# A change to a kernel

A Trainium2 kernel in raw Bass. Each change is traced through the code before it is run; then its result is given, and at the end why.

## The inputs

From the reference program:

~~~python
kernel_name = 'mk_adaln_d1_jaxref_r4_69b49a'
~~~

The reference program's inputs, by name, type and shape:

~~~text
L0_attn_out: float32 [4, 2048, 256]
L0_attn_Ww: float32 [256, 256]
L0_attn_Wr: float32 [256, 256]
L0_attn_decay: float32 [4]
L0_attn_log_alpha: float32 [4]
L0_ffn_w1_w: float32 [1024, 256]
L0_ffn_w1_s: float32 [1024]
L0_ffn_w2_w: float32 [1024, 256]
L0_ffn_w2_s: float32 [1024]
L0_ffn_h1_w: float32 [1024, 1024]
L0_ffn_h1_s: float32 [1024]
L0_ffn_h2_w: float32 [1024, 1024]
L0_ffn_h2_s: float32 [1024]
L0_ffn_w3_w: float32 [256, 1024]
L0_ffn_w3_s: float32 [256]
L0_c: float32 [4, 256]
L0_wmod: float32 [256, 1536]
~~~

## The kernel

This version passes the check below. Parts that the changes do not touch are left out, as marked.

~~~python
from contextlib import ExitStack
import numpy as np
import concourse.bass as bass
from concourse import mybir
F32 = mybir.dt.float32
F32R = mybir.dt.float32r
I32 = mybir.dt.int32
U16 = mybir.dt.uint16
ACT = mybir.ActivationFunctionType
ALU = mybir.AluOpType
AX = mybir.AxisListType
P = 128
B, T, D = 4, 2048, 256
H, DH, C = 4, 64, 64
HID = 1024
KT = D // P
HK = HID // P
NB = B // 2
NP = NB * (H // 2)
STEPS = T // C
TOK = NB * P
HB = C // 2
SB = 8
FS = SB - 1
FS_ROWS = {1: (7, 6), 2: (5, 4), 3: (3, 2, 1)}
# ... lines 26 to 31 stand in the diff
BLK_H2 = BLK_H1 + HK * HK
BLK_W3 = BLK_H2 + HK * HK
BLOCKS = BLK_W3 + HK * KT
SLOT = 8
SLOTS = BLOCKS // SLOT
UNIT_SLOTS = 2
CO_E, CO_DIST, CO_ID = 0, 1, 2
# ... lines 39 to 72 left out
def adaln_block(nc, x, wts, wv, wr, wmod, cT, scales, s3, decay, const, out):
    with ExitStack() as ctx:
        def sb(name, shape, dt=F32, c=ctx):
            return c.enter_context(nc.sbuf_tensor(name, [P] + list(shape), dt))
        def sem(name):
            return ctx.enter_context(nc.semaphore(name))
        def sems(name, n):
            return [sem(f"{name}{i}") for i in range(n)]
        main(nc, ctx, sb, sem, sems, x, wts, wv, wr, wmod, cT, scales, s3, decay, const, out)
def main(nc, ctx, sb, sem, sems, x, wts, wv, wr, wmod, cT, scales, s3, decay, const, out):
    pow_dram = nc.dram_tensor("decay_powers", (H, P), F32, kind="Internal").ap()
    duo = [ctx.enter_context(nc.psum_tensor(f"duo{i}", [P, 2, 512], F32)) for i in range(2)]
    solo = [ctx.enter_context(nc.psum_tensor(f"solo{i}", [P, 512], F32)) for i in range(2)]
    mlp = [ctx.enter_context(nc.psum_tensor(f"mlp{i}", [P, 512], F32)) for i in range(2)]
# ... lines 87 to 89 left out
    wv_sb = sb("wv_sb", [KT, D])
# ... lines 91 to 104 left out
    state = sb("state", [NP, 2, DH])
    rT = [sb(f"rT{i}", [NP, 2, C + 1]) for i in range(2)]
# ... lines 107 to 133 left out
    x_in, x_next = sem("x_in"), sem("x_next")
    decay_in, first_in, const_in, c_in, small_in = sem("decay_in"), sem("first_in"), sem("const_in"), sem("c_in"), sem("small_in")
    wmod_in, hi_in = sems("wmod_in", 2), sems("hi_in", SLOTS // UNIT_SLOTS)
    exp_ready, gamma_ready, pow_ready = sem("exp_ready"), sem("gamma_ready"), sem("pow_ready")
    pow_turned, pow_row, pow_out, pow_in, pow_full = sem("pow_turned"), sem("pow_row"), sem("pow_out"), sem("pow_in"), sem("pow_full")
    gate_done, gates_wide = sem("gate_done"), sem("gates_wide")
    rounded, checked, flag_col, flag_row, flag_set = sems("rounded", 2), sem("checked"), sem("flag_col"), sem("flag_row"), sem("flag_set")
    spread_done, mod_full, gates_spread, col_full = (sem(k) for k in (
        "spread_done", "mod_full", "gates_spread", "col_full"))
    shift_ready, gates_ready, cols_ready, near_tables, tables_ready, heads_ready, wr_ready = (sem(k) for k in (
        "shift_ready", "gates_ready", "cols_ready", "near_tables", "tables_ready", "heads_ready", "wr_ready"))
    pool_done, cleared, warm_set = sem("pool_done"), sem("cleared"), sem("warm_set")
    ident = con[:, CO_ID:CO_ID + P]
    st1 = sb("st1", [NB, 6])
    mv1 = sb("mv1", [NB, 2])
    ve1 = sb("ve1", [NB])
    rstd1 = sb("rstd1", [NB])
    h = sb("h", [NB, D])
    r = sb("r", [NB, D])
    ss = sb("ss", [NB * H])
# ... lines 154 to 166 stand in the diff
    sub_term = sb("sub_term", [2 * NP, SB])
    step_and_inv = sb("step_and_inv", [2, 2 * NP, HB])
    step_n, first_inv_t = (step_and_inv[:, i] for i in range(2))
    inv = sb("inv", [2 * NP, HB])
    diag = sb("diag", [2 * NP, C])
# ... lines 172 to 177 left out
    x1 = [sb(f"x1_{i}", [NB, D]) for i in range(2)]
# ... lines 179 to 182 left out
    xn2 = sb("xn2", [NB, D])
# ... lines 184 to 186 left out
    y = sb("y", [NB, D])
    unused = sb("unused", [1])
    w_full = sb("w_full", [SLOT, P])
    ln1_stats, ln1_mv, ln1_ve, ln1_rstd = sem("ln1_stats"), sem("ln1_mv"), sem("ln1_ve"), sem("ln1_rstd")
    h_mid, h_ready, sq_ready, ss_ready = sem("h_mid"), sem("h_ready"), sem("sq_ready"), sem("ss_ready")
    ss_floor, rinv_ready, r_ready, gah_ready, base_ready = (sem(k) for k in (
        "ss_floor", "rinv_ready", "r_ready", "gah_ready", "base_ready"))
# ... lines 194 to 199 stand in the diff
    low_ready, rows_ready, term_ready, sub_ready = sem("low_ready"), sem("rows_ready"), sem("term_ready"), sem("sub_ready")
    inv_ready, inv_t_ready, inv_moved, diag_ready = sem("inv_ready"), sem("inv_t_ready"), sem("inv_moved"), sem("diag_ready")
    step_full, step_ready, square_turned, square_ready = (sem(k) for k in (
        "step_full", "step_ready", "square_turned", "square_ready"))
    first_full, first_ready, rest_full = sem("first_full"), sem("first_ready"), sem("rest_full")
    mi_full, mi_ready, own_full, own_ready = sem("mi_full"), sem("mi_ready"), sem("own_full"), sem("own_ready")
    pred_full, inter_full, u_ready, vn_full, vn_ready, ds_full, state_ready = (sem(k) for k in (
        "pred_full", "inter_full", "u_ready", "vn_full", "vn_ready", "ds_full", "state_ready"))
    state_decayed = sem("state_decayed")
    o_state_ready, oT_ready, ao_full, ao_scaled, x1_ready = sem("o_state_ready"), sem("oT_ready"), sem("ao_full"), sem("ao_scaled"), sem("x1_ready")
    ln2_stats, ln2_mv, ln2_ve, ln2_rstd, xn2_ready = (sem(k) for k in (
        "ln2_stats", "ln2_mv", "ln2_ve", "ln2_rstd", "xn2_ready"))
    h2T_full, h2_ready, xh_ready, xl_ready = sem("h2T_full"), sem("h2_ready"), sem("xh_ready"), sem("xl_ready")
    l_full, l_act, l_ready = sems("l_full", 3), sems("l_act", 3), sems("l_ready", 3)
    prod_ready, l1_hi = sem("prod_ready"), sem("l1_hi")
    y_full, y_mid, y_ready = sems("y_full", NB), sems("y_mid", NB), sem("y_ready")
    y_out = sem("y_out")
    y_last = sems("y_last", NB)
    w_in = sem("w_in")
    y_half = sems("y_half", NB)
    layers = [(name, m, 0) for name in ("l1", "l2", "l3") for m in range(HK)]
    late = [("l3", m, 0) for m in range(HK)]
    def listed(first, columns, between):
        items = list(first)
# ... lines 224 to 246 stand in the diff
        ("intra", 0), ("fs", 0), ("fs", 1), ("fs", 2), ("fs", 3), ("expand", 0), ("far", 0), ("stats", 0, 1), ("check", 2), ("n", 1),
        ("warm", WARM_LINK), ("n", 2), ("warm", WARM_LINK), ("n", 3), ("heads", 1), ("warm", WARM_LINK), ("norm", 0, 1), ("round", 0), ("square", 0, 1), ("length", 0, 1),
        ("solve", 0), ("check", 3), ("unit", 0, 1), ("wr", 0), ("keys", 0), ("solve", 1), ("start", 0, 1), ("check", 4), ("round", 1), ("residual", 0), ("state", 0),
        ("gram", 1, 1), ("rg", 0, 1), ("intra", 0, 1), ("check", 5), ("fs", 0, 1), ("attn_out", 0), ("values", 0, 1), ("pred", 0, 1), ("warm_end", WARM_FLAG))]
    opening = [(*item, 0) for item in (
        ("norm2", 0), ("turn", 0), ("fs", 1), ("flag", 0), ("u", 0), ("flag", 1), ("ln2", 0), ("ln2", 1), ("parts", 0), ("residual", 0),
        ("round", 2), ("silu", 0))]
    second = listed([], layers[:2 * HK], {
        ("l1", 0): [("fs", 2, 0)],
        ("l1", 2): [("fs", 3, 0)],
        ("l1", 4): [("expand", 0, 0), ("far", 0, 0)],
        ("l1", 7): [("n", 1, 0), ("stats", 0, 1)],
        ("l2", 0): [("round", 3, 0), ("n", 2, 0), ("norm", 0, 1)],
# ... lines 260 to 265 left out
        ("l2", 7): [("round", 10, 0), ("values", 0, 1), ("norm2", 0, 1), ("gram", 0, 1), ("intra", 0, 1), ("residual", 0, 1)],
    })
    third = listed([], late + layers[:2 * HK], {
        ("l3", 0): [("round", 11, 0), ("fs", 0, 0)],
        ("l3", 1): [("round", 12, 0), ("pred", 0, 0), ("turn", 0, 0), ("u", 0, 0), ("fs", 1, 0)],
        ("l3", 2): [("round", 13, 0), ("fs", 2, 0)],
        ("l3", 3): [("fs", 3, 0)],
        ("l3", 4): [("ln2", 0, 0), ("expand", 0, 0), ("stats", 0, 1)],
        ("l3", 5): [("ln2", 1, 0)],
        ("l3", 6): [("n", 1, 0), ("far", 0, 0), ("norm", 0, 1), ("residual", 0, 1), ("square", 0, 1)],
        ("l3", 7): [("parts", 0, 0), ("silu", 0, 0), ("length", 0, 1), ("n", 2, 0), ("y", 0, 0), ("unit", 0, 1), ("y", 1, 0), ("n", 3, 0)],
        ("l1", 0): [("start", 0, 1)],
        ("l1", 2): [("gram", 0, 1), ("intra", 0, 1)],
# ... lines 279 to 288 stand in the diff
        return words.bitcast(U16).rearrange("p (n two) -> p two n", two=2)[:, 0, :]
    def walk(part, n, g, items):
        for name, k, ahead in items:
            a = n + ahead
            if isinstance(n, int):
                if (name, k, ahead) in late or name == "y":
                    happens = 2 <= n <= STEPS + 1
                elif name in ("l1", "l2", "norm2", "turn", "ln2", "parts", "silu"):
                    happens = 1 <= n <= STEPS
                else:
                    happens = a < STEPS
# ... lines 300 to 304 left out
    def begun(n, items):
        if items is mixed:
            return min(n + 2, STEPS) if isinstance(n, int) else n + 2
        return 3 if items is third else n + 1
# ... lines 309 to 311 left out
    def run(eng, step):
        step(1, 1, second)
        step(2, 0, third)
        passes = (STEPS - 5) // PASS
        with nc.Fori(0, passes, engines=(eng.engine,), hint_back_edge=True) as i:
            for j in range(PASS):
                step(PASS * i + 3 + j, (3 + j) % 2, mixed)
        for n in range(3 + PASS * passes, STEPS + 2):
            step(n, n % 2, mixed)
    def after(eng, semaphore, value):
        if not isinstance(value, int) or value > 0:
            eng.wait_ge(semaphore, value)
# ... lines 324 to 329 stand in the diff
        return y if second_one(a) else xin
    def h_of(a):
        return x1[1] if second_one(a) else h
    def turned_h(a):
        return mlp[0][:] if second_one(a) else duo[0][:, 0, :]
# ... lines 335 to 337 left out
        bank = mlp[e] if second_one(a) else duo[1][:, e, :]
        return bank[:, 0:NP * (C + 1)].rearrange("p (q n) -> p q n", n=C + 1)
    gated = [mlp[0], mlp[1], solo[0]]
    def nth(n, k):
        return HK * n - (HK - 1 - k)
# ... lines 343 to 350 left out
    unit = {key[:2]: u for u, key in enumerate(layers)} | {("y", b): 3 * HK + 2 * b for b in range(NB)}
    def units_done(m, u):
        return UNITS * m - (UNITS - 1 - u)
    def store_last(eng, c):
        for b in range(NB):
            eng.wait_ge(y_last[b], 1)
            eng.dma_start(tokens(out, c, STEPS - 1)[:, b:b + 1, :], y[half(c), b:b + 1, :]).then_inc(y_out, 16)
    with nc.Block() as block:
        @block.sync
        def _(sp):
# ... lines 361 to 364 left out
            def load_layers(m):
                for k in range(HK):
                    if k == 0:
                        after(sp, y_full[NB - 1], m - 1)
                    else:
                        sp.wait_ge(l_full[0], nth(m, k - 1))
                    load([(KT * i, w + KT * k, KT) for i, w in enumerate((BLK_W1, BLK_W2))])
                for k in range(HK):
                    if k == 0:
                        sp.wait_ge(l_full[0], nth(m, HK - 1))
                    else:
                        sp.wait_ge(l_full[1], nth(m, k - 1))
                    load([(0, BLK_H1 + HK * k, HK)])
            def load_late(m):
                for k in range(HK):
                    if k == 0:
                        sp.wait_ge(l_full[1], nth(m, HK - 1))
                    else:
                        sp.wait_ge(l_full[2], nth(m, k - 1))
                    load([(0, BLK_H2 + HK * k, HK)])
            def load_last(m):
                for k in range(NB):
                    if k == 0:
                        sp.wait_ge(l_full[2], nth(m, HK - 1))
# ... lines 389 to 393 left out
            def program(general):
                run(sp, lambda *args: step(general, *args))
# ... lines 396 to 401 left out
                sp.wait_ge(keys_in, 64 * (n + 1))
                for c in range(2):
                    sp.dma_start(last[C * c:C * c + 1], r[C * c + C - 1:C * c + C]).then_inc(last_in, 16)
            def move_inverse(a):
# ... lines 406 to 411 stand in the diff
            def attention(a, p):
                sp.wait_ge(base_ready, a + 1)
                if not isinstance(a, int) or a + 1 < STEPS:
                    load_tokens(a + 1)
                sp.wait_ge(r_ready, a + 1)
                keys(p)
# ... lines 418 to 429 stand in the diff
                        move_inverse(n + 1)
                    if not whole and n == STEPS + 1:
                        store_last(sp, 0)
                    else:
                        sp.wait_ge(y_ready, n - 1)
                        for c in range(2):
                            sp.dma_start(tokens(out, c, n - 2), y[half(c)]).then_inc(y_out, 16)
                if general and (whole or n <= STEPS):
# ... lines 438 to 443 stand in the diff
            sp.dma_start(con[:, CO_FIRST:CO_N], const[:, CO_FIRST:CO_N]).then_inc(const_in, 16)
            sp.wait_ge(wmod_in[1], 16)
            for i in range(SLOTS // UNIT_SLOTS):
                if i >= 2:
# ... lines 448 to 455 left out
                if i == 4:
                    sp.wait_ge(cleared, 1)
                    sp.wait_ge(r_ready, 1)
# ... lines 459 to 463 left out
            sp.wait_ge(r_ready, 2)
# ... lines 465 to 472 left out
            sp.wait_ge(y_out, 32 * (STEPS + 1))
        @block.gpsimd
        def _(pool):
            def rsqrt(dst, src, done):
                pool.tensor_tensor(dst[:], src[:], minus_half[:, 0:src.shape[1]], ALU.pow).then_inc(done, 1)
            def stats(a):
                pool.wait_ge(ln1_ve, a + 1)
                rsqrt(rstd1, ve1, ln1_rstd)
            def length(a):
# ... lines 482 to 487 left out
            def step(n, g, items):
                def part(name, k, a, p):
                    now = a + 1
                    if name == "round":
                        for u in ROUNDS_POOL.get(k, ()):
                            slot = slice(SLOT * u, SLOT * (u + 1))
                            pool.wait_ge(checked, u // UNIT_SLOTS + 1)
                            pool.tensor_copy(w_hi[:, slot, :], w_raw[:, slot, :]).then_inc(rounded[1], 1)
# ... lines 496 to 501 left out
                    if name == "residual":
                        if items is alone:
                            pool.wait_ge(gates_ready, NB)
                        if items is alone:
                            pool.wait_ge(r_ready, 2)
                        if items is opening:
                            pool.wait_ge(xl_ready, n)
                        pool.wait_ge(h_ready, now)
# ... lines 510 to 513 left out
                    if name == "rg":
                        if items is alone:
                            pool.wait_ge(heads_ready, 1)
                        pool.wait_ge(rT_ready, now)
                        pool.tensor_tensor(rg[:].rearrange("p (b q) c n -> p b (q c) n", b=NB),
                                           rT[p][:].rearrange("p (b q) c n -> p b (q c) n", b=NB)[:, :, :, 1:C + 1],
                                           head_decay[:].rearrange("p q c n -> p (q c) n").unsqueeze(1).to_broadcast([P, NB, H, C]),
                                           ALU.mult).then_inc(rg_ready, 1)
# ... lines 522 to 529 left out
                    if name == "l1":
                        pool.wait_ge(l1_hi, nth(n, k))
# ... lines 532 to 570 left out
        def _(act):
            def block_diagonal(a):
# ... lines 573 to 577 left out
                ins.then_inc(diag_ready, 1)
            def new_values(a):
                act.wait_ge(vn_full, a + 1)
                act.copy(vn[:].rearrange("p q e n -> p (q e n)"), solo[1][:]).then_inc(vn_ready, 1)
            def step(n, g, items):
                def part(name, k, a, p):
# ... lines 584 to 590 left out
                    if name == "round":
                        for u in ROUNDS_ACT.get(k, ()):
                            slot = slice(SLOT * u, SLOT * (u + 1))
                            act.wait_ge(checked, u // UNIT_SLOTS + 1)
                            act.copy(w_hi[:, slot, :], w_raw[:, slot, :]).then_inc(rounded[0], 1)
                    if name == "spread":
                        act.wait_ge(gate_done, 5)
                        act.copy(gate_cols[:].rearrange("p g k b n -> p (g k b) n"),
                                 gate_col[:].rearrange("p g k b -> p (g k b)").unsqueeze(2).to_broadcast([P, 2 * KT * B, C])).then_inc(gates_wide, 1)
                    if name == "gates":
                        for b in range(NB):
                            act.wait_ge(gates_spread, b + 1)
                            act.copy(mods[:, b, 2:4, :], mlp[b][:].rearrange("p (k d) -> p k d", k=2)).then_inc(gates_ready, 1)
                        act.wait_ge(cols_ready, 1)
# ... lines 605 to 611 stand in the diff
                    if name == "gram":
                        act.wait_ge(gram_full, now)
                        after(act, far_ready, a)
                        for e in range(2):
                            act.copy(gram[:, e], grams(a, e)[:, :, 0:C]).then_inc(gram_ready[e], 1)
                    if name == "n" and k == 3:
                        block_diagonal(a)
                    if name == "lead" or name == "solve" and k == 0:
                        act.wait_ge(own_full, now)
                        act.copy(vn[:].rearrange("p q e n -> p (q e n)"), solo[1][:]).then_inc(own_ready, 1)
                        act.wait_ge(mi_full, now)
                        act.activation(mi[:].rearrange("p k n -> p (k n)"), duo[0][:, 1, 2 * NP * HB:4 * NP * HB], ACT.Copy, scale=-1.0).then_inc(mi_ready, 1)
                    if name == "old":
                        act.wait_ge(inter_full, a)
                        act.copy(o_state[:].rearrange("p (b q) n -> p b (q n)", b=NB), duo[1][:, :, NP * DH:2 * NP * DH]).then_inc(o_state_ready, 1)
# ... lines 627 to 639 left out
                    if name == "l1":
                        act.wait_ge(l_full[0], nth(n, k))
                        if k >= 2:
                            act.wait_ge(prod_ready, nth(n, k - 2))
                        act.activation(gate[k % 2][:], gated[k % 3][:, 0:TOK], ACT.Silu,
                                       scale=scale_sb[:, 0, k:k + 1]).then_inc(l_act[0], 1)
                        for j in ([k - 1] if k > 0 else []) + ([k] if k == HK - 1 else []):
                            act.wait_ge(prod_ready, nth(n, j))
                            act.copy(act_hi[0][:, j, :], full[j % 3][:]).then_inc(l1_hi, 1)
                    if name in ("l2", "l3"):
                        layer, m = (1 if name == "l2" else 2), of_step(name, k, n)
                        act.wait_ge(l_full[layer], nth(m, k))
                        if k >= 2:
                            act.wait_ge(l_ready[layer], nth(m, k - 2))
                        else:
                            act.wait_ge(l_ready[layer - 1], nth(m, HK - 2 + k))
                        s = scale_sb[:, layer + 1, k:k + 1]
                        act.activation(full[k % 2][:], mlp[k % 2][:, 0:TOK], ACT.Gelu, scale=s)
                        act.activation(act_hi[layer % 2][:, k, :], mlp[k % 2][:, 0:TOK], ACT.Gelu, scale=s).then_inc(l_act[layer], 1)
                walk(part, n, g, items)
            act.dma_start(cT_sb[:], cT).then_inc(c_in, 16)
            act.dma_start(wmod_sb[:, :, 0:2 * D], wmod[:, :, 0:2 * D]).then_inc(wmod_in[0], 16)
# ... lines 662 to 665 left out
            act.dma_start(wmod_sb[:, :, 2 * D:6 * D], wmod[:, :, 2 * D:6 * D]).then_inc(wmod_in[1], 16)
# ... lines 667 to 672 left out
            act.activation(ca1[:, 1, :], duo[1][:, 1, D:2 * D], ACT.Identity, bias=1.0).then_inc(shift_ready, 1)
# ... lines 674 to 681 left out
        def _(dve):
# ... lines 683 to 693 left out
            def norm(name, nxt):
                a = nxt - 1
                if name == "stats":
                    if second_one(a):
                        dve.wait_ge(x_next, 32)
                    else:
                        dve.wait_ge(x_in, 32 * nxt - 32 if not isinstance(a, int) or a > 1 else 32)
                    norm_stats(x_of(a), st1, mv1, ve1, nxt, ln1_stats, ln1_mv, ln1_ve)
                if name == "norm":
# ... lines 703 to 705 left out
                    h_a, x_a = h_of(a), x_of(a)
# ... lines 707 to 712 left out
                    ins.then_inc(h_ready, 1)
                if name == "square":
                    dve.wait_ge(h_ready, nxt)
# ... lines 716 to 721 left out
                if name == "unit":
                    dve.wait_ge(rinv_ready, nxt)
                    dve.tensor_tensor(r[:].rearrange("p b (h d) -> p (b h) d", h=H), h_of(a)[:].rearrange("p b (h d) -> p (b h) d", h=H),
                                      rinv[:].unsqueeze(2).to_broadcast([P, NB * H, DH]), ALU.mult).then_inc(r_ready, 1)
# ... lines 726 to 737 left out
            def step(n, g, items):
                def low_part(layer, k):
                    dve.tensor_tensor(act_lo[layer % 2][:, k, :], full[k % 2][:], act_hi[layer % 2][:, k, :].bitcast(F32),
                                      ALU.subtract).then_inc(l_ready[layer], 1)
                def part(name, k, a, p):
# ... lines 743 to 754 left out
                            a = NPAIR + H + hp
                            ins = dve.tensor_scalar(wr_turned[:, hp, :], wr_turned[:, hp, :], gam[:, a:a + 1], None, ALU.mult)
                        ins.then_inc(wr_ready, 1)
                    if name == "start":
                        dve.wait_ge(rT_full, now)
# ... lines 760 to 765 stand in the diff
                        dve.tensor_tensor(by_head, by_head,
                                          tail_decay[:].unsqueeze(1).unsqueeze(3).to_broadcast([P, NB, H, DH]), ALU.mult).then_inc(kg_ready, 1)
                    if name == "intra":
                        if items is alone:
                            dve.wait_ge(tables_ready, 1)
                        dve.wait_ge(gram_ready[1], now)
                        for e in range(2):
                            ins = dve.tensor_tensor(intra[p][:, e], grams(a, e)[:, :, 1:C + 1], intra_mask[:, e].rearrange("p b q n -> p (b q) n"), ALU.mult)
                        ins.then_inc(intra_ready, 1)
                    if name == "u":
                        dve.wait_ge(v_ready, now)
                        dve.wait_ge(pred_full, a)
                        by_head = v[p][:].rearrange("p b (q e d) -> p e (b q) d", e=2, d=DH)
                        dve.tensor_tensor(by_head, by_head, duo[0][:, :, 0:NP * DH].rearrange("p e (q d) -> p e q d", q=NP), ALU.subtract).then_inc(u_ready, 1)
                    if name == "fs" and k == 0:
                        dve.wait_ge(near_ready, now)
                        dve.tensor_reduce(low[:], near[:].rearrange("p e q (a n) -> p (e q) n a", n=SB), AX.X, ALU.add).then_inc(low_ready, 1)
                        dve.tensor_copy(sub[:], con[:, CO_EYE:CO_EYE + SB].unsqueeze(1).to_broadcast([P, 2 * NP, SB])).then_inc(sub_ready, 1)
                    if name == "fs" and k > 0:
                        rows, at = {}, 0
# ... lines 786 to 816 left out
                    if name == "state":
# ... lines 818 to 822 left out
                        if items is alone:
                            dve.tensor_copy(o, outputs).then_inc(oT_ready, 1)
                            dve.tensor_copy(s, change).then_inc(state_ready, 1)
                        else:
# ... lines 827 to 829 left out
                            dve.tensor_tensor(s, s, change, ALU.add).then_inc(state_ready, 1)
                    if name == "attn_out":
# ... lines 832 to 834 left out
                        dve.tensor_tensor(xo[:], duo[1][:, 0, :].rearrange("p (b n) -> p b n", b=NB),
                                          ga, ALU.mult).then_inc(ao_scaled, 1)
                        dve.wait_ge(ao_scaled, now)
# ... lines 838 to 852 left out
                    if name == "l1":
                        dve.wait_ge(l_act[0], nth(n, k))
                        if k >= 3:
                            dve.wait_ge(l_ready[0], nth(n, k - 3))
                        up, s = gated[k % 3][:, TOK:2 * TOK], scale_sb[:, 1, k:k + 1]
                        dve.scalar_tensor_tensor(full[k % 3][:], up, s, gate[k % 2][:], ALU.mult, ALU.mult).then_inc(prod_ready, 1)
                    if name in ("l2", "l3"):
                        layer, m = (1 if name == "l2" else 2), of_step(name, k, n)
                        dve.wait_ge(l_act[layer], nth(m, k))
                        low_part(layer, k)
                    if name == "y":
# ... lines 864 to 867 left out
                        dve.tensor_tensor(y[:, k, :], mlp[k][:, 0:D], gbs[:, k, :], ALU.mult).then_inc(y_mid[k], 1)
# ... lines 869 to 930 left out
            dve.tensor_copy(pow_row_sb[0:H, :], solo[1][0:H, 0:P]).then_inc(pow_row, 1)
# ... lines 932 to 934 left out
            dve.tensor_scalar(ca1[:, 0, :], duo[1][:, 0, D:2 * D], 1.0, None, ALU.add).then_inc(shift_ready, 1)
# ... lines 936 to 945 left out
        def _(pe):
# ... lines 947 to 961 left out
            def old_state(b, hp, c, e):
                q, col = b * (H // 2) + hp, NP * DH + (2 * hp + c) * C
                return pe.matmul(duo[1][half(1 - e), b, col:col + C], state[half(e), q, c, :], rg[half(e), q, c, :], start=True, stop=True)
            def corner(m, e, q, c):
                return pe.matmul(solo[1][quarter(c, 1), q * P + DH * e:q * P + DH * e + DH], mi[quarter(c, 0), m, :],
# ... lines 967 to 970 left out
            def step(general, n, g, items):
                def weights_in(m, u):
                    pe.wait_ge(w_in, 32 * units_done(m, u))
                def product(dst, w, parts, is_first, is_last):
                    for i, part in enumerate(parts):
# ... lines 976 to 982 stand in the diff
                        if k == 2:
                            pe.wait_ge(v_ready, begun(n, items))
                        if k == 0:
                            if items is second:
                                pe.wait_ge(rounded[1], 4)
# ... lines 988 to 992 left out
                        if k >= 3:
                            pe.wait_ge(prod_ready, nth(n, k - 3))
                        if general:
                            weights_in(n, unit[name, k])
                        for i, w in enumerate((BLK_W1, BLK_W2)):
                            for j in range(KT):
                                mm = product(bank[:, i * TOK:(i + 1) * TOK], (w_hi[:, w + KT * k + j, :], w_full[:, KT * i + j, :]),
                                             (xh[:, j, :], xl[:, j, :]), j == 0, j == KT - 1)
                        mm.then_inc(l_full[0], 1)
                    if name in ("l2", "l3"):
# ... lines 1003 to 1028 stand in the diff
                    rows = slice(k * P, (k + 1) * P)
                    if k == 0 and js[0] == 0:
                        pe.wait_ge(l_act[2], nth(m, HK - 2))
                        if items is third:
                            pe.wait_ge(rounded[1], 9)
                    if k == 1 and js[0] == 0:
                        pe.wait_ge(l_act[2], nth(m, HK - 1))
                    for j in js:
                        if first_time:
                            pe.wait_ge(l_ready[2], nth(m, j))
                        u, first = unit["y", k] + j // (HK // 2), KT * (j % (HK // 2))
                        if general and first == 0:
                            weights_in(m, u)
                        w3 = w_hi[:, BLK_W3 + KT * j:BLK_W3 + KT * (j + 1), :].rearrange("p a n -> p (a n)")
                        w3_full = w_full[:, first:first + KT, :].rearrange("p a n -> p (a n)")
                        for i, part in enumerate((hi, lo)):
                            ops = (part[:, j, rows].bitcast(F32), w3_full) if general else (part[:, j, rows], w3)
                            mm = pe.matmul(mlp[k][:, 0:D], *ops, start=j == 0 and i == 0, stop=j == HK - 1 and i == 1)
                        if general and j == HK // 2 - 1:
                            mm.then_inc(y_half[k], 1)
                    if js[-1] == HK - 1:
# ... lines 1050 to 1057 stand in the diff
                        last_layer(0, True, range(HK - 1))
                    if name == "y" and k == 1 and not general:
                        last_layer(1, False, range(HK // 2))
                        last_layer(0, True, range(HK - 1, HK))
                        last_layer(1, False, range(HK // 2, HK))
                    if name == "gates":
                        pe.wait_ge(cols_ready, 1)
                        pe.wait_ge(gates_wide, 1)
                        for b in range(NB):
                            for i in range(2 * KT):
                                mm = pe.transpose(mlp[b][:, i * P:(i + 1) * P], gate_cols[:, i // KT, i % KT, 2 * b:2 * b + 2, :].rearrange("p b n -> p (b n)"), ident)
                            mm.then_inc(gates_spread, 1)
# ... lines 1070 to 1073 left out
                    if name == "flag" and k == 0:
                        pe.wait_ge(flag_col, 1)
                        pe.transpose(duo[1][0:1, 1, 0:P], any_low[:], ident).then_inc(flag_row, 1)
                    if name == "ready":
                        pe.wait_ge(small_in, 5 * 16)
                    if name == "tables":
# ... lines 1080 to 1082 left out
                        pe.matmul(solo[0][:, 0:H * C], con[:, CO_TURN:CO_TURN + P], flat, start=True, stop=True).then_inc(pow_full, 1)
                    if name == "heads" and k == 0:
                        flat = hank[:].rearrange("p h n -> p (h n)")
                        pe.matmul(solo[1][:, 0:H * C], con[:, CO_ROW:CO_ROW + P], flat, start=True, stop=True).then_inc(pow_full, 1)
                    if name == "start":
                        pe.wait_ge(h_ready, now)
                        if second_one(a):
                            pe.wait_ge(gates_ready, NB)
                        else:
                            after(pe, state_ready, a if items is second else a - 1)
# ... lines 1093 to 1099 stand in the diff
                            mm = pe.transpose(in_r[:, q * P:(q + 1) * P], r[:, b, hp * P:(hp + 1) * P], ident)
                        mm.then_inc(rT_full, 1)
# ... lines 1102 to 1116 stand in the diff
                        pe.wait_ge(rT_ready, now)
                        if second_one(a):
                            pe.wait_ge(hT_ready, now)
                        if items is second:
                            pe.wait_ge(ao_scaled, a)
                        for q, c, e in blocks:
                            mm = pe.matmul(grams(a, e)[half(c), q, :], rT[p][half(e), q, c, 0:C], rT[p][half(e), q, c, :], start=True, stop=True)
# ... lines 1124 to 1131 stand in the diff
                            mm = pe.matmul(duo[0][half(c), e, q * DH:(q + 1) * DH], rT[p][half(e), q, c, 0:C],
                                           state[half(e), q, c, :], start=True, stop=True)
                        mm.then_inc(pred_full, 1)
                    if name == "n":
                        pe.wait_ge(const_in, 16)
                        if k == 1:
                            pe.wait_ge(cross_ready, now)
                            pe.wait_ge(inv_ready, now)
                            if items is third:
                                pe.wait_ge(state_ready, a)
                        if k == 2:
                            pe.wait_ge(step_ready, now)
                            pe.wait_ge(inv_t_ready, now)
                            if items is third:
                                pe.wait_ge(ao_scaled, a)
# ... lines 1147 to 1149 left out
                        for m in range(2 * NP) if k == 1 else ():
                            for c in range(2):
                                mm = first_term(m, c, c)
                        for e, q, c, i in quarters if k > 1 else ():
                            rows, m = quarter(c, i), e * NP + q
                            if k == 2:
                                mm = square_and_term(m, rows)
                            if k == 3:
                                back = quarter(1 - c if items is mixed else c, i)
                                mm = pe.matmul(of_head(duo[1][back, 1, 0:2 * NP * HB])[:, m, :], square_t[rows, m, :], first_two[rows, m, :], start=True, stop=True)
                        mm.then_inc({1: step_full, 2: first_full, 3: rest_full}[k], 1)
# ... lines 1161 to 1180 left out
                    if name == "lead" or name == "solve" and k == 0:
# ... lines 1182 to 1187 left out
                        pe.wait_ge(diag_ready, now)
# ... lines 1189 to 1191 left out
                        else:
                            pe.wait_ge(rg_ready, a)
# ... lines 1194 to 1211 left out
                    if name == "solve" and k == 1:
# ... lines 1213 to 1215 left out
                        for e, q, c, i in quarters:
                            if i == 0:
                                mm = corner(e * NP + q, e, q, c)
                        mm.then_inc(vn_full, 1)
                    if name == "state":
# ... lines 1221 to 1225 left out
                        for q, c, e in blocks:
                            mm = pe.matmul(duo[0][half(e), c, NP * C + q * DH:NP * C + (q + 1) * DH], kg[p][half(c), q, e, :],
                                           vn[half(c), q, e, :], start=True, stop=True)
                        mm.then_inc(ds_full, 1)
                    if name == "attn_out":
# ... lines 1231 to 1233 left out
                        for b in range(NB):
                            for hp in range(H // 2):
                                mm = pe.matmul(duo[1][:, 0, b * D:(b + 1) * D], o_state[:, b * (H // 2) + hp, :], wr_turned[:, hp, :],
                                               start=hp == 0, stop=hp == H // 2 - 1)
                        mm.then_inc(ao_full, 1)
                    if name == "turn":
# ... lines 1240 to 1242 left out
                        for kt in range(KT):
                            for b in range(NB):
                                mm = pe.transpose(solo[1][:, (kt * NB + b) * P:(kt * NB + b + 1) * P], xn2[:, b, kt * P:(kt + 1) * P], ident)
                        mm.then_inc(h2T_full, 1)
                walk(part, n, g, items)
            def shift(b):
                for k in range(KT):
                    mm = pe.matmul(duo[1][:, b, :], scB[:, k, 2 * b:2 * b + 2, :].rearrange("p b n -> p (b n)"), wmod_sb[:, k, 0:2 * D],
# ... lines 1251 to 1262 left out
            for q, col in enumerate([c * D + k * P for c in (3, 4, 2, 5) for k in range(KT)]):
                for k in range(KT):
                    mm = pe.matmul(mlp[0][:, B * q:B * q + B], wmod_sb[:, k, col:col + P], scT[:, k, :], start=k == 0, stop=k == KT - 1)
# ... lines 1266 to 1306 left out
~~~

## The check

Each version is built for the chip and then run in the instruction-level simulator with its race detector on. The run must end, and the outputs must be finite and agree with the reference within bounds. A version can fail by a data race, a semaphore race, a deadlock, NaN or inf, wrong values, a read of memory that it has not written, or a refusal by the build. The simulator fills memory that was never written with NaN and refuses most reads of bytes that still belong to an earlier tile.

## Change 1, to the kernel above

~~~diff
--- before.py
+++ after.py
@@ -26,6 +26,10 @@
 FS_PARTS = len(FS_ROWS)
 MASKS = 3
 PASS = 12
+BETWEEN = 3
+SQ = 32
+SQS = P // SQ
+MOVES = 16 * SQS * SQS
 EPS = 1e-5
 BLK_W1, BLK_W2 = 0, HK * KT
 BLK_H1 = BLK_W2 + HK * KT
@@ -154,13 +158,14 @@
     ssm = sb("ssm", [NB * H])
     rinv = sb("rinv", [NB * H])
     base = [sb(f"base{i}", [NB, D]) for i in range(2)]
-    hT = sb("hT", [KT, NB, P])
+    hT = sb("hT", [NB, KT, P])
     v = [sb(f"v{i}", [NB, D]) for i in range(2)]
     kg = [sb(f"kg{i}", [NP, 2, DH]) for i in range(2)]
     gram = sb("gram", [2, NP, C])
     intra = [sb(f"intra{i}", [2, NP, C]) for i in range(2)]
     rg = sb("rg", [NP, 2, C])
     near, cross, far = (sb(k, [2, NP, C]) for k in ("near", "cross", "far"))
+    h_blocks, r_blocks = (t[:].rearrange("p e q n -> p (e q n)") for t in (near, cross))
     low = sb("low", [2 * NP, SB])
     sub = sb("sub", [2 * NP, SB])
     sub_rows = sb("sub_rows", [2 * NP * 2 * SB])
@@ -194,6 +199,7 @@
     hT_full, hT_ready, rT_full, rT_ready = (sem(k) for k in ("hT_full", "hT_ready", "rT_full", "rT_ready"))
     v_full, v_ready, kg_ready = sem("v_full"), sem("v_ready"), sem("kg_ready")
     keys_in, last_in = sem("keys_in"), sem("last_in")
+    h_turned, r_turned, hT_in, rT_in = sem("h_turned"), sem("r_turned"), sem("hT_in"), sem("rT_in")
     gram_full, intra_ready, rg_ready = sem("gram_full"), sem("intra_ready"), sem("rg_ready")
     gram_ready, silu_loaded = sems("gram_ready", 2), sem("silu_loaded")
     near_ready, cross_ready, far_ready = sem("near_ready"), sem("cross_ready"), sem("far_ready")
@@ -224,23 +230,21 @@
         for item in columns:
             items += [item] + between.get(item[:2], [])
         return items
-    mixed = listed([("rg", 0, 0), ("start", 0, 1)], late + layers[:2 * HK], {
-        ("l3", 0): [("norm2", 0, 0)],
-        ("l3", 1): [("values", 0, 1), ("pred", 0, 0), ("gram", 0, 1), ("turn", 0, 0), ("intra", 0, 1), ("u", 0, 0)],
-        ("l3", 2): [("fs", 0, 1)],
-        ("l3", 3): [("fs", 1, 1)],
-        ("l3", 4): [("fs", 2, 1)],
-        ("l3", 5): [("ln2", 0, 0), ("fs", 3, 1)],
-        ("l3", 6): [("ln2", 1, 0), ("expand", 0, 1)],
+    mixed = listed([("rg", 0, 0), ("norm2", 0, 0)], late + layers[:2 * HK], {
+        ("l3", 1): [("values", 0, 1), ("pred", 0, 0), ("gram", 0, 1), ("turn", 0, 0), ("intra", 0, 1), ("u", 0, 0), ("fs", 0, 1)],
+        ("l3", 2): [("fs", 1, 1), ("residual", 0, 1)],
+        ("l3", 3): [("fs", 2, 1)],
+        ("l3", 4): [("fs", 3, 1)],
+        ("l3", 5): [("ln2", 0, 0), ("expand", 0, 1)],
+        ("l3", 6): [("ln2", 1, 0)],
         ("l3", 7): [("parts", 0, 0), ("silu", 0, 0), ("y", 0, 0), ("y", 1, 0)],
-        ("l1", 7): [("lead", 0, 0), ("far", 0, 1), ("stats", 0, 2)],
-        ("l2", 0): [("old", 0, 0), ("norm", 0, 2)],
+        ("l1", 7): [("stats", 0, 2), ("lead", 0, 0), ("far", 0, 1)],
+        ("l2", 0): [("old", 0, 0), ("norm", 0, 2), ("flip", 0, 2)],
         ("l2", 1): [("keys", 0, 0)],
         ("l2", 2): [("join", 0, 0), ("square", 0, 2)],
         ("l2", 3): [("length", 0, 2)],
-        ("l2", 4): [("n", 3, 1), ("state", 0, 0)],
-        ("l2", 5): [("unit", 0, 2)],
-        ("l2", 6): [("attn_out", 0, 0), ("residual", 0, 2)],
+        ("l2", 4): [("n", 3, 1), ("unit", 0, 2), ("state", 0, 0), ("flip", 1, 2)],
+        ("l2", 6): [("attn_out", 0, 0)],
     })
     alone = [(*item, 0) if len(item) == 2 else item for item in (
         ("check", 0), ("ready", 0), ("start", 0), ("spread", 0), ("tables", 0), ("gram", 0), ("heads", 0), ("check", 1), ("values", 0), ("gates", 0), ("warm", WARM_CHAIN),
@@ -279,10 +283,10 @@
         ("l1", 7): [("solve", 0, 0), ("fs", 0, 1), ("fs", 1, 1)],
         ("l2", 0): [("old", 0, 0), ("values", 0, 1), ("keys", 0, 0), ("fs", 2, 1)],
         ("l2", 1): [("solve", 1, 0), ("fs", 3, 1), ("expand", 0, 1), ("stats", 0, 2)],
-        ("l2", 2): [("state", 0, 0), ("norm", 0, 2)],
+        ("l2", 2): [("state", 0, 0), ("norm", 0, 2), ("flip", 0, 2)],
         ("l2", 3): [("far", 0, 1), ("n", 1, 1), ("square", 0, 2)],
-        ("l2", 4): [("length", 0, 2), ("attn_out", 0, 0), ("residual", 0, 2)],
-        ("l2", 5): [("n", 2, 1), ("unit", 0, 2)],
+        ("l2", 4): [("length", 0, 2), ("attn_out", 0, 0)],
+        ("l2", 5): [("n", 2, 1), ("unit", 0, 2), ("flip", 1, 2)],
         ("l2", 7): [("n", 3, 1)],
     })
     def low_halves(words):
@@ -324,6 +328,8 @@
     def tokens(dram, c, t):
         rows = slice(t * C, (t + 1) * C) if isinstance(t, int) else bass.ds(t * C, C)
         return dram[c::2, rows, :].rearrange("b p d -> p b d")
+    def moved(a):
+        return not isinstance(a, int) or a > 3
     def second_one(a):
         return isinstance(a, int) and a == 1
     def x_of(a):
@@ -406,6 +412,22 @@
                 sp.wait_ge(inv_t_ready, a + 1)
                 for c in range(2):
                     sp.dma_start(first_inv_t[half(1 - c)], square_t[half(c)]).then_inc(inv_moved, 16)
+            def move_blocks(a, p):
+                sp.wait_ge(v_full, a)
+                sp.wait_ge(h_turned, a - 3)
+                blocks_of = h_blocks.rearrange("p (q c n) -> p q c n", q=NP, n=SQ)
+                for i in range(SQS):
+                    for c in range(SQS):
+                        to = hT[SQ * c:SQ * c + SQ].rearrange("p b k n -> p (b k) n")
+                        sp.dma_start(to[:, :, SQ * i:SQ * i + SQ], blocks_of[SQ * i:SQ * i + SQ, :, c, :]).then_inc(hT_in, 16)
+                sp.wait_ge(pred_full, a - 2)
+                sp.wait_ge(rg_ready, a - 2)
+                sp.wait_ge(r_turned, a - 3)
+                blocks_of = r_blocks.rearrange("p (q c n) -> p q c n", q=NP, n=SQ)
+                for i in range(SQS):
+                    at = 1 + SQ * (i % 2)
+                    for c in range(SQS):
+                        sp.dma_start(rT[p][SQ * c:SQ * c + SQ, :, i // 2, at:at + SQ], blocks_of[SQ * i:SQ * i + SQ, :, c, :]).then_inc(rT_in, 16)
             def load_tokens(t):
                 for c in range(2):
                     sp.dma_start(xin[half(c)], tokens(x, c, t)).then_inc(x_in, 16)
@@ -418,12 +440,12 @@
                 last_token(a)
             def step(general, n, g, items):
                 whole = not isinstance(n, int)
-                if items is mixed and (whole or n + 1 < STEPS):
-                    attention(n + 1, 1 - g)
                 if whole or 2 <= n <= STEPS + 1:
                     if general:
                         load_late(n - 1)
                         load_last(n - 1)
+                    if items is mixed and (whole or n + 1 < STEPS):
+                        attention(n + 1, 1 - g)
                     if items is third:
                         attention(n + 1, 1 - g)
                     if items is mixed and (whole or n + 1 < STEPS):
@@ -438,6 +460,8 @@
                     load_layers(n)
                 if items is second:
                     attention(n + 1, 1 - g)
+                if items in (third, mixed) and (whole or n + 2 < STEPS):
+                    move_blocks(n + 2, g)
             sp.dma_start(dec[:], decay).then_inc(decay_in, 16)
             sp.dma_start(con[:, 0:CO_FIRST], const[:, 0:CO_FIRST]).then_inc(first_in, 16)
             load_tokens(0)
@@ -605,7 +629,7 @@
                         act.wait_ge(small_in, 5 * 16)
                     if name == "start":
                         act.wait_ge(hT_full, now)
-                        act.copy(hT[:].rearrange("p k b n -> p (k b n)"), turned_h(a)).then_inc(hT_ready, 1)
+                        act.copy(hT[:].rearrange("p b k n -> p (b k n)"), turned_h(a)).then_inc(hT_ready, 1)
                     if name == "values":
                         act.wait_ge(v_full, now)
                         act.copy(v[p][:].rearrange("p b n -> p (b n)"), solo[0][:]).then_inc(v_ready, 1)
@@ -760,6 +784,14 @@
                         rT_cols, before = (rT[i][:].rearrange("p q c n -> p (q c) n") for i in (p, 1 - p))
                         dve.tensor_copy(rT_cols[:, :, 0:1], before[:, :, C:C + 1])
                         dve.tensor_copy(rT_cols[:, :, 1:C + 1], turned_r(a).rearrange("p (q n) -> p q n", n=C)).then_inc(rT_ready, 1)
+                    if name == "flip" and k == 0:
+                        dve.wait_ge(h_ready, now)
+                        dve.transpose(h_blocks, h[:].rearrange("p b d -> p (b d)")).then_inc(h_turned, 1)
+                    if name == "flip" and k == 1:
+                        dve.wait_ge(r_ready, now)
+                        dve.transpose(r_blocks, r[:].rearrange("p b d -> p (b d)")).then_inc(r_turned, 1)
+                        rT_cols, before = (rT[i][:].rearrange("p q c n -> p (q c) n") for i in (p, 1 - p))
+                        dve.tensor_copy(rT_cols[:, :, 0:1], before[:, :, C:C + 1]).then_inc(rT_ready, 1)
                     if name == "keys":
                         dve.wait_ge(keys_in, 64 * now)
                         by_head = kg[p][:].rearrange("p (b q) e d -> p b (q e) d", b=NB)
@@ -976,7 +1008,7 @@
                         general_ops = (w[1], part.bitcast(F32)) if general else (w[0], part)
                         mm = pe.matmul(dst, *general_ops, start=is_first and i == 0, stop=is_last and i == 1)
                     return mm
-                def layer(name, k):
+                def layer(name, k, js=range(HK)):
                     bank = gated[k % 3] if name == "l1" else mlp[k % 2]
                     m = of_step(name, k, n)
                     if name == "l1":
@@ -1003,26 +1035,28 @@
                         i = 1 if name == "l2" else 2
                         hi, lo = act_hi[(i - 1) % 2], act_lo[(i - 1) % 2]
                         w = (BLK_H1 if i == 1 else BLK_H2) + HK * k
-                        if k < 2:
-                            pe.wait_ge(prod_ready if i == 1 else l_act[i - 1], nth(m, HK - 2 + k))
-                        if k >= 2:
-                            pe.wait_ge(l_act[i], nth(m, k - 2))
-                        if general:
-                            weights_in(m, unit[name, k])
-                        if items is mixed and name == "l2" and k == 2 and (not isinstance(n, int) or n + 1 < STEPS):
-                            pe.wait_ge(inv_moved, 32 * n - 64)
-                        if items is second:
-                            pe.wait_ge(rounded[0], k + 1)
-                        if i == 2 and isinstance(n, int) and n == 2:
-                            if k < 5:
-                                pe.wait_ge(rounded[0], 9 + k)
-                            else:
-                                pe.wait_ge(rounded[1], k)
-                        for j in range(HK):
+                        if js[0] == 0:
+                            if k < 2:
+                                pe.wait_ge(prod_ready if i == 1 else l_act[i - 1], nth(m, HK - 2 + k))
+                            if k >= 2:
+                                pe.wait_ge(l_act[i], nth(m, k - 2))
+                            if general:
+                                weights_in(m, unit[name, k])
+                            if items is mixed and name == "l2" and k == 2 and (not isinstance(n, int) or n + 1 < STEPS):
+                                pe.wait_ge(inv_moved, 32 * n - 64)
+                            if items is second:
+                                pe.wait_ge(rounded[0], k + 1)
+                            if i == 2 and isinstance(n, int) and n == 2:
+                                if k < 5:
+                                    pe.wait_ge(rounded[0], 9 + k)
+                                else:
+                                    pe.wait_ge(rounded[1], k)
+                        for j in js:
                             if k == 0:
                                 pe.wait_ge(l_ready[i - 1], nth(m, j))
                             mm = product(bank[:, 0:TOK], (w_hi[:, w + j, :], w_full[:, j, :]), (hi[:, j, :], lo[:, j, :]), j == 0, j == HK - 1)
-                        mm.then_inc(l_full[i], 1)
+                        if js[-1] == HK - 1:
+                            mm.then_inc(l_full[i], 1)
                 def last_layer(k, first_time, js):
                     m = n - 1
                     hi, lo = act_hi[0], act_lo[0]
@@ -1050,8 +1084,15 @@
                         mm.then_inc(y_full[k], 1)
                 def part(name, k, a, p):
                     now = a + 1
-                    if name in ("l1", "l2", "l3"):
+                    paired = name == "l3" and k < 2 and items is mixed and not general
+                    if name in ("l1", "l2", "l3") and not paired:
                         layer(name, k)
+                    if paired and k == 0:
+                        layer("l3", 0, range(HK - 1))
+                    if paired and k == 1:
+                        layer("l3", 1, range(BETWEEN))
+                        layer("l3", 0, range(HK - 1, HK))
+                        layer("l3", 1, range(BETWEEN, HK))
                     if name == "y" and general:
                         last_layer(k, k == 0, range(HK))
                     if name == "y" and k == 0 and not general:
@@ -1093,7 +1134,7 @@
                         h_a, in_h, in_r = h_of(a), turned_h(a), turned_r(a)
                         for kt in range(KT):
                             for b in range(NB):
-                                mm = pe.transpose(in_h[:, (kt * NB + b) * P:(kt * NB + b + 1) * P], h_a[:, b, kt * P:(kt + 1) * P], ident)
+                                mm = pe.transpose(in_h[:, (b * KT + kt) * P:(b * KT + kt + 1) * P], h_a[:, b, kt * P:(kt + 1) * P], ident)
                         mm.then_inc(hT_full, 1)
                         pe.wait_ge(r_ready, now)
                         for q, (b, hp) in enumerate(pair_of):
@@ -1102,15 +1143,20 @@
                     if name == "values":
                         if items is alone:
                             pe.wait_ge(tables_ready, 1)
-                        pe.wait_ge(hT_ready, now)
+                        if items is not mixed:
+                            pe.wait_ge(hT_ready, now)
                         if items in (second, third):
                             pe.wait_ge(prod_ready, nth(n, HK - 3))
                         if items is mixed:
-                            pe.wait_ge(rT_ready, n + 1)
+                            pe.wait_ge(hT_in, MOVES * n - 2 * MOVES)
+                            pe.wait_ge(rT_in, MOVES * n - 2 * MOVES)
+                            pe.wait_ge(rT_ready, now)
                             pe.wait_ge(prod_ready, nth(n - 1, HK - 3))
+                            pe.wait_ge(ao_scaled, n)
+                            pe.wait_ge(state_ready, n)
                         for b in range(NB):
                             for kt in range(KT):
-                                mm = pe.matmul(solo[0][:, b * D:(b + 1) * D], hT[:, kt, b, :], wv_sb[:, kt, :], start=kt == 0, stop=kt == KT - 1)
+                                mm = pe.matmul(solo[0][:, b * D:(b + 1) * D], hT[:, b, kt, :], wv_sb[:, kt, :], start=kt == 0, stop=kt == KT - 1)
                         mm.then_inc(v_full, 1)
                     if name == "gram":
                         pe.wait_ge(const_in, 16)
@@ -1124,8 +1170,12 @@
                         mm.then_inc(gram_full, 1)
                     if name == "pred":
                         pe.wait_ge(const_in, 16)
-                        pe.wait_ge(hT_ready, now if items is alone else begun(n, items))
-                        pe.wait_ge(rT_ready, now if items is alone else begun(n, items))
+                        if items is mixed and isinstance(n, int):
+                            pe.wait_ge(ao_scaled, n)
+                            pe.wait_ge(state_ready, n)
+                        if items is not mixed:
+                            pe.wait_ge(hT_ready, now if items is alone else begun(n, items))
+                            pe.wait_ge(rT_ready, now if items is alone else begun(n, items))
                         if items is alone:
                             pe.wait_ge(state_ready, a)
                         for q, c, e in blocks:
~~~

### Trace

1. Hunks in order.
 - Constants: BETWEEN=3, SQ=32, SQS=4, MOVES=256.
 - `hT` becomes [NB, KT, P], the same size. `h_blocks` and `r_blocks` are views of `near` and `cross`. Four semaphores are added.
 - `mixed` loses `start`. It gains `flip` 0/1 for a=n+2, and `residual` becomes ahead 1. `third` gains the flips and loses `residual` ahead 2.
 - SP: `move_blocks(n+2, g)` is added, and mixed `attention` goes after `load_last`.
 - ACT and PE use the new hT order. DVE gains two transposes and a column copy.
 - PE: `layer` takes `js`, l3 0/1 are interleaved in mixed, and the waits in `values` and `pred` change.

2. Coverage of steps. `start` serves a=0, 1 (alone), 2 (second, n=1) and 3 (third, n=2). The flips serve a=4 at n=2, a=5 at n=3, up to a=31 at n=29, since `a < STEPS`. SP moves for n+2<32, so also a=4..31. No a is missed or doubled. `moved` has no visible use.

3. Are the block indices right? A 32×32 block transpose gives out[32i+f, 32j+t] = in[32i+t, 32j+f]. A row has 512 columns, split q=4, c=4, n=32. Column q*128+32c is feature block c of pair q=(b,kt). The DMA takes partitions 32i.. and writes partitions 32c.. of hT, tokens 32i.., shape [32,4,32] on both sides. PE reads `hT[:, b, kt, :]`, which agrees, and `in_h` uses (b*KT+kt) in the remaining `start`. For r, token block i goes to chunk i//2, column 1+32*(i%2), so columns 1..64 are filled. `rT` has C+1=65. Column 0 comes from the DVE copy of the previous column 64. The values match what `start` made.

4. Legality: the transpose is SBUF to SBUF, [128,512], both dimensions multiples of 32, as the Trainium skill's DMA page states for 32×32 blocks. Partitions of each DMA come from dim 0 only. The Trainium skill does not state a 4-byte limit for this transpose.

5. Counts. Each move is 16 DMAs of 16, so 256. At n=3, `values` (a=4) waits 256*3-512=256; at n=4, 512; at n=30, 7168 = 28 moves, a=4..31. The full total is awaited. Could two batches mix? The next h batch waits `v_full >= a`, met only after the values that waited for the last batch. The next r batch follows it on SP. Closed.

6. hT overwrite: move(4) waits `v_full` 4, values 0..3 finished. Good. rT overwrite: move(a) writes rT of parity a. Readers of a-2 are gram and pred on PE, rg on Pool, and the DVE copy of column 64 for a-1. `pred_full >= a-2` matches u's `pred_full, a` numbering; gram precedes it on PE. `rg_ready >= a-2` matches PE's `rg_ready, a`. `r_turned >= a-3` comes from a transpose after the DVE copy for a-1. Closed.

7. `rT_ready` now says only that column 0 is written. Who reads columns 1..64 on it alone? gram waits `rT_ready`, but PE has already waited `rT_in` in `values`, earlier in l3 1. Pool's rg(n) waits `rT_ready, n+1`, met two steps earlier. Its data: values(n) ran in step n-1 on PE before l1. Pool's l1 parts wait `l1_hi`, which ACT raises after `l_full[0]`, after those values. So Pool is ordered behind `rT_in`. The flip's read of column 64 of a-1 follows `intra`, which waited `gram_ready[1]` of a-1. Closed by chain.

8. The flip's write of column 0 of rT parity a: pred(a-2) read columns 0:C; `u` waited `pred_full` on DVE earlier in the step. The moves touch columns 1..64 only, so they are disjoint.

9. Scratch reuse. `near` is written by the flip at l2 0, after fs 0..3 and expand of n+1 on DVE. It is next written as `near` after the next gram, and PE passed `hT_in` and `rT_in` before that gram. `cross` is written by flip 1, after `state` in mixed. PE's n 3 precedes its state matmuls, and the DVE state follows their completion by its need for ds; the exact wait is in left-out lines. In third, n 1 and n 2 precede flip 1. The mixed readers of `cross` are in left-out lines, so this part rests on PE order before state.

10. r and keys: unit(n+2) overwrites r while SP's keys(n+1) could be reading. last_token waits `keys_in`, then `move_inverse`; PE waits `inv_moved` at l2 2, and DVE's l2 2 low part waits ACT after that product. unit sits at l2 4, still later.

11. residual(n+1) at l3 2: norm(n+2) at l2 0 overwrites h. DVE's l1 k>=3 waits `l_ready[0]`, from Pool's l1 parts in order after residual. `base` parity n-1 was read by attn_out(n-1); Pool's part of attn_out(n-1), before residual, follows DVE's later statistics. SP's attention(n+1) wants `base_ready` n+2: at n=3 that is 5, residuals 0..4. It is reached, since l3 items need only moves of the previous step.

12. SP order in general mode: load_late, load_last, attention, move_inverse, store, load_layers, move_blocks. load_last needs l3 and y products, which need nothing of attention(n+1); x for stats is wanted at l1 7. move_blocks wants the flips of the same step and its data is wanted only in the next. No cycle.

13. Interleaved l3: l3 0 runs j 0..6 with `l_ready` waits, l3 1 j 0..2, l3 0 j 7 with its wait and increment, l3 1 j 3..7. Banks mlp[0] and mlp[1] differ, start is set at j==0 once each, and both `js[0]==0` entry waits stay. `l_full[2]` rises in order 0, 1. No item stands between them in `mixed`.

14. PSUM: values, gram and pred lose start's waits. `values` adds `ao_scaled, n` and `state_ready, n`: attn_out(n-1) and state(n-1) done. At integer n, `pred` repeats them, which covers n=31 where values is absent. The n 3 result in duo[1] is consumed by ACT's block_diagonal before its l2 5 activation, which PE awaits at l2 7. Closed.

15. Forecast: the riskiest new access is Pool's rg reading DMA-written rT on `rT_ready` only; the chain `rT_in` → `l_full[0]` → `l1_hi` closes it. What remains is the unseen users of `near` and `cross`, and unseen waits on `hT_full` or `rT_full`. The printed lines point to a pass.

Verdict before the run: it passes the check (chance of passing: 77 in 100).

### Result

The version failed with a data race.

~~~text
PsumBankConflict: PSUM bank conflict (core 0): PE WRITE(duo1) and the earlier Activation READ(duo1) both use PSUM bank 3, partitions 64-95, and nothing orders them: the earlier instruction is Activation instruction #175 and engine PE is only synchronized with Activation instructions through #173.
Prior Instruction I-5230 : ACT Activation out=[dt.float32@diag_set+32:[[512, 128], [64, 8], [1, 32]]] in=[dt.float32@duo1_set+512:[[1024, 128], [1, 256]], 0, dt.float32@con_set+335:[[688, 128], [1, 1]], 0] func=ActivationFunctionType.Copy  update:S[diag_ready]++1
Current Instruction I-29192 :  PE Matmult out=[dt.float32@duo1_set+66048:[[1024, 64], [1, 65]]] in=[dt.float32@rT0_set+33345:[[520, 64], [1, 65]], dt.float32@rT0_set+33345:[[520, 64], [1, 64]]] start_tensor_calc=True stop_tensor_calc=True tile_size=(64, 64) tile_position=(64, 64) 
~~~

## Trying a fix

The message names PE writing duo1 bank 3 from rT0, which is `gram` of an even a, while Activation #175 reads that bank in `block_diagonal`; PE is synchronized only through #173. The first mixed step, n=3, fits: it runs `gram` for a=4. `third` at n=2 ends with `("l2", 7): [("n", 3, 1)]`, so ACT runs `block_diagonal(3)` after the l2 7 activations. Before `gram`, PE waits `l_act[1]` for l2 7, likely #173. Previously `values` waited `hT_ready` from an ACT copy queued behind `block_diagonal`; `if items is not mixed:` removed that order. Step 14's argument through l2 5 holds only after a mixed step. A repair must order `gram` a after `block_diagonal(a - 1)`, which is `diag_ready` at a. The wait belongs at `gram`, since `pred` and `values` do not write duo1.

~~~diff
--- before.py
+++ after.py
@@ -1166,4 +1166,6 @@
                         if items is second:
                             pe.wait_ge(ao_scaled, a)
+                        if items is mixed:
+                            pe.wait_ge(diag_ready, a)
                         for q, c, e in blocks:
                             mm = pe.matmul(grams(a, e)[half(c), q, :], rT[p][half(e), q, c, 0:C], rT[p][half(e), q, c, :], start=True, stop=True)
~~~

`diag_ready` rises once per `block_diagonal`, as the wait `diag_ready, now` in `lead` shows, so count a means a=0..a-1 are read out. At n=3 that includes the read named. The call stands in the previous step on ACT and its PE input is issued before this wait, so no cycle arises. The count of the next step needs this `gram`, so it cannot come early. The remaining risk is a second fault hidden behind this one, chiefly at left-out users of `near` and `cross`. Chance of passing: 76 in 100.

The patched version passed the check.

The run confirms that ordering `gram` behind `diag_ready` at a removes the reported conflict, and it shows no second fault; the patched version was not run on a chip. The patch cures the fault and gives up no part of the change, only the unordered overlap of the two accesses. After a `mixed` step the wait adds nothing, because PE's wait on `l_act[1]` for `l2` 7 already covers `block_diagonal`.

## Why change 1 failed

The Trainium skill's PSUM page gives the rule: a TensorE write and a ScalarE read of one bank and quadrant at once raise `PSUM_COLLISION`, and colliding readers mostly get wrong data. A chip is exposed whenever the two meet; how often they would meet was not measured.

What protected these lines was `("start", 0, 1)` at the head of `mixed`: its `hT` copy ran on ACT, and PE awaited it. The new waits on DMA, DVE and `rT_ready` do not reach ACT's read.

The trace in hindsight. Step 14 went wrong: "The n 3 result in duo[1] is consumed by ACT's block_diagonal before its l2 5 activation, which PE awaits at l2 7. Closed." That holds inside `mixed`, where `("n", 3, 1)` stands at `("l2", 4)`. The first mixed step follows `third`, where the read comes after the last `l2` activation. The first `l_act` value awaited by PE that would cover it is that of `l_act[2]`, at `l3` 2, after `gram(4)`. The step assumed one schedule for every predecessor.

The same step says `values`, `gram` and `pred` lose start's waits and lists the new ones. It never asks what the removed `pe.wait_ge(hT_ready, now)` had proved about earlier ACT instructions. Setting the last items of `third` beside the first PE waits of `mixed` at n=3 would have shown that none reaches `diag_ready` 4. Step 13 checked the two `l3` products for their own banks, start flags, entry waits and order of `l_full[2]`, which holds but says nothing about bank 3.

To carry over. When a wait on another engine's result is dropped, for instance because a DMA now makes the data, list the earlier instructions of that engine which the wait also proved finished, and repeat this at each seam between schedules, here the first `mixed` step after `third`.
